# MoE dispatch and return path: deeper tile rings, linear per-slot result stores, and a gather by slot in place of the scatter by token

A Trainium2 kernel in raw Bass, reviewed for correctness before it was run.

## The reference

~~~python
import numpy as np
import jax
import jax.numpy as jnp
def _softmax(x, axis=-1):
    return jax.nn.softmax(x, axis=axis)
def _gelu(x):
    return jax.nn.gelu(x, approximate=True)
def _silu(x):
    return jax.nn.silu(x)
def _sigmoid(x):
    return jax.nn.sigmoid(x)
def _layernorm(x, axis=-1, eps=1e-05):
    m = jnp.mean(x, axis=axis, keepdims=True)
    v = jnp.var(x, axis=axis, keepdims=True)
    return (x - m) / jnp.sqrt(v + eps)
def _scatter_add(tgt, idx, src, axis=0):
    return tgt.at[idx].add(src)
def _segment_sum(src, seg, n):
    return jax.ops.segment_sum(src, seg, n)
kernel_name = 'mk_macaron_d1_jaxref_r8_032874'
def setup_inputs(seed: int=0):
    np.random.seed(seed)
    _w = jnp.asarray
    def _L0_attn_setup():
        import jax, jax.numpy as jnp
        import numpy as np
        BATCH, SEQ, D_MODEL, N_HEADS, D_HEAD = (2, 256, 256, 16, 128)
        ATTN_SCALE = np.sqrt(D_HEAD).astype(np.float32)
        IGNORE = jnp.float32(-100000.0)
        key = jax.random.key(seed)
        ks = jax.random.split(key, 5)
        init = 1.0 / np.sqrt(D_MODEL)
        return {'x': jax.random.normal(ks[0], (BATCH, SEQ, D_MODEL), jnp.float32), 'W_Q': jax.random.normal(ks[1], (N_HEADS, D_MODEL, D_HEAD), jnp.float32) * init, 'W_K': jax.random.normal(ks[2], (N_HEADS, D_MODEL, D_HEAD), jnp.float32) * init, 'W_V': jax.random.normal(ks[3], (N_HEADS, D_MODEL, D_HEAD), jnp.float32) * init, 'W_O': jax.random.normal(ks[4], (N_HEADS, D_HEAD, D_MODEL), jnp.float32) * init, 'b_Q': jnp.zeros((N_HEADS, D_HEAD), jnp.float32), 'b_K': jnp.zeros((N_HEADS, D_HEAD), jnp.float32), 'b_V': jnp.zeros((N_HEADS, D_HEAD), jnp.float32), 'b_O': jnp.zeros((D_MODEL,), jnp.float32)}
    _L0_attn_in = _L0_attn_setup()
    def _L0_ffn_setup():
        import jax, jax.numpy as jnp
        import numpy as np
        H = 256
        E = 8
        TOP_K = 2
        I_MOE = 176
        I_SH = 704
        BS, NT = (2, 64)
        key = jax.random.key(seed)
        ks = jax.random.split(key, 7)
        s = lambda d: (1.0 / np.sqrt(d)).astype(np.float32)
        return {'hidden_states': jax.random.normal(ks[0], (BS, NT, H), jnp.float32), 'gate_w': jax.random.normal(ks[1], (E, H), jnp.float32) * s(H), 'w1': jax.random.normal(ks[2], (E, 2 * I_MOE, H), jnp.float32) * s(H), 'w2': jax.random.normal(ks[3], (E, H, I_MOE), jnp.float32) * s(I_MOE), 'shared_gate_up_w': jax.random.normal(ks[4], (2 * I_SH, H), jnp.float32) * s(H), 'shared_down_w': jax.random.normal(ks[5], (H, I_SH), jnp.float32) * s(I_SH), 'shared_gate_w': jax.random.normal(ks[6], (1, H), jnp.float32) * s(H)}
    _L0_ffn_in = _L0_ffn_setup()
    _d = {'L0_attn_x': _L0_attn_in['x'], 'L0_attn_W_Q': _L0_attn_in['W_Q'], 'L0_attn_W_K': _L0_attn_in['W_K'], 'L0_attn_W_V': _L0_attn_in['W_V'], 'L0_attn_W_O': _L0_attn_in['W_O'], 'L0_attn_b_Q': _L0_attn_in['b_Q'], 'L0_attn_b_K': _L0_attn_in['b_K'], 'L0_attn_b_V': _L0_attn_in['b_V'], 'L0_attn_b_O': _L0_attn_in['b_O'], 'L0_ffn_gate_w': _L0_ffn_in['gate_w'], 'L0_ffn_w1': _L0_ffn_in['w1'], 'L0_ffn_w2': _L0_ffn_in['w2'], 'L0_ffn_shared_gate_up_w': _L0_ffn_in['shared_gate_up_w'], 'L0_ffn_shared_down_w': _L0_ffn_in['shared_down_w'], 'L0_ffn_shared_gate_w': _L0_ffn_in['shared_gate_w']}
    _x0 = _d['L0_attn_x']
    _d['L0_attn_x'] = jax.random.normal(jax.random.fold_in(jax.random.key(seed), 1), (4, 256, 256), dtype=_x0.dtype)
    del _x0
    return _d
def reference(L0_attn_x, L0_attn_W_Q, L0_attn_W_K, L0_attn_W_V, L0_attn_W_O, L0_attn_b_Q, L0_attn_b_K, L0_attn_b_V, L0_attn_b_O, L0_ffn_gate_w, L0_ffn_w1, L0_ffn_w2, L0_ffn_shared_gate_up_w, L0_ffn_shared_down_w, L0_ffn_shared_gate_w):
    def _L0_attn_ref(x, W_Q, W_K, W_V, W_O, b_Q, b_K, b_V, b_O):
        import jax, jax.numpy as jnp
        import numpy as np
        BATCH, SEQ, D_MODEL, N_HEADS, D_HEAD = (2, 256, 256, 16, 128)
        ATTN_SCALE = np.sqrt(D_HEAD).astype(np.float32)
        IGNORE = jnp.float32(-100000.0)
        q = jnp.einsum('bpd,hde->bphe', x, W_Q) + b_Q
        k = jnp.einsum('bpd,hde->bphe', x, W_K) + b_K
        v = jnp.einsum('bpd,hde->bphe', x, W_V) + b_V
        scores = jnp.einsum('bqhe,bkhe->bhqk', q, k) / ATTN_SCALE
        S = x.shape[1]
        causal = jnp.tril(jnp.ones((S, S), bool))
        scores = jnp.where(causal, scores, IGNORE)
        attn = jax.nn.softmax(scores, axis=-1)
        z = jnp.einsum('bkhe,bhqk->bqhe', v, attn)
        out = jnp.einsum('bqhe,hed->bqd', z, W_O) + b_O
        return out
    def _L0_ffn_ref(hidden_states, gate_w, w1, w2, shared_gate_up_w, shared_down_w, shared_gate_w):
        import jax, jax.numpy as jnp
        import numpy as np
        H = 256
        E = 8
        TOP_K = 2
        I_MOE = 176
        I_SH = 704
        BS, NT = (2, 64)
        bs, nt, h = hidden_states.shape
        x = hidden_states.reshape(-1, h)
        T = x.shape[0]
        gu = x @ shared_gate_up_w.T
        g, u = jnp.split(gu, 2, axis=-1)
        shared = jax.nn.silu(g) * u @ shared_down_w.T
        shared = jax.nn.sigmoid(x @ shared_gate_w.T) * shared
        logits = x @ gate_w.T
        probs = jax.nn.softmax(logits.astype(jnp.float32), axis=-1)
        top_w, top_i = jax.lax.top_k(probs, TOP_K)
        top_w = top_w / jnp.sum(top_w, axis=-1, keepdims=True)
        combine = jnp.zeros((T, E), top_w.dtype).at[jnp.arange(T)[:, None], top_i].set(top_w)
        gu_e = jnp.einsum('th,eih->tei', x, w1)
        ge, ue = jnp.split(gu_e, 2, axis=-1)
        he = jax.nn.silu(ge) * ue
        ye = jnp.einsum('tei,ehi->teh', he, w2)
        out = jnp.einsum('teh,te->th', ye, combine.astype(x.dtype)) + shared
        return out.reshape(bs, nt, h)
    x = L0_attn_x
    x = x + 0.5 * _L0_ffn_ref(_layernorm(x, axis=-1), L0_ffn_gate_w, L0_ffn_w1, L0_ffn_w2, L0_ffn_shared_gate_up_w, L0_ffn_shared_down_w, L0_ffn_shared_gate_w)
    x = x + _L0_attn_ref(_layernorm(x, axis=-1), L0_attn_W_Q, L0_attn_W_K, L0_attn_W_V, L0_attn_W_O, L0_attn_b_Q, L0_attn_b_K, L0_attn_b_V, L0_attn_b_O)
    x = x + 0.5 * _L0_ffn_ref(_layernorm(x, axis=-1), L0_ffn_gate_w, L0_ffn_w1, L0_ffn_w2, L0_ffn_shared_gate_up_w, L0_ffn_shared_down_w, L0_ffn_shared_gate_w)
    return x
_drawn_inputs = setup_inputs
def setup_inputs(seed=0):
    import zlib
    import numpy as np
    out = dict(_drawn_inputs(seed))
    spreads = {'L0_attn_b_Q': (0.0, 0.1),
     'L0_attn_b_K': (0.0, 0.1),
     'L0_attn_b_V': (0.0, 0.1),
     'L0_attn_b_O': (0.0, 0.1)}
    factors = {}
    for name, (base, spread) in spreads.items():
        noise = np.random.default_rng([zlib.crc32(name.encode()), seed]).standard_normal(out[name].shape)
        drawn = base * np.exp(spread * noise) if base else spread * noise
        out[name] = jnp.asarray(drawn.astype(out[name].dtype))
    for name, factor in factors.items():
        out[name] = (out[name] * factor).astype(out[name].dtype)
    return out
~~~

## The kernel before

This version passed the check below.

Parts that the change does not touch are left out, as marked.

~~~python
import numpy as np
import concourse.bass as bass
from concourse import mybir
from contextlib import ExitStack
FP32 = mybir.dt.float32
FP32R = mybir.dt.float32r
BF16 = mybir.dt.bfloat16
I32 = mybir.dt.int32
ALU = mybir.AluOpType
ACT = mybir.ActivationFunctionType
AX = mybir.AxisListType
P = 128
BATCH, SEQ, D = 4, 256, 256
TOK = BATCH * SEQ
NT = TOK // P
KD = D // P
HALF = 512
NE = 8
TOP_K = 2
IM = 176
IC = IM // 2
ISH = 704
SC = -(-ISH // P)
LASTW = ISH - (SC - 1) * P
assert 2 * LASTW == P
CH = 2 * KD * P
WGU = 2 * KD * ISH
STW = 3 * D
NG = NE + 1
NH, DH = 16, 128
NP = NH // 2
NM = TOP_K * NT + NE - 1
VOID = -(-NM // NT) * NT
AHEAD = 2
INV_AT = 5
ADDS = (0, 0, 0, 1, 1, 1)
WARM = (24, 7, 8, 16, 8, 14)
STEPS = 6
OUT_LAG = 6
NST = 4
EPS = 1e-5
IGNORE = -100000.0
BIG = 3.0e38
INV_SCALE = 1.0 / float(np.sqrt(np.float32(DH)))
POOL_JOBS_FIRST = (1, 4, 5, 6, 7, 8, 9, 10, 11)
POOL_JOBS_SECOND = (0, 1, 2, 3, 4, 5)
POOL_LATE = (13, 15, 17, 19)
CUTS_FIRST = (3, 4, 6, 8, 10, 12, 19, 23)
CUTS_SECOND = (0, 1, 2, 4, 5, 6, 7, 8)
XN_OUT = (1, 3)
R1 = 8
C_ID = 0
C_DESC = C_ID + P
C_M128 = C_DESC + NE
C_LT = C_M128 + NT
C_MI = C_LT + NE * NE
C_MP = C_MI + NM
C_P = C_MP + NM
C_J = C_P + 1
C_VOID = C_J + TOP_K * NT
C_EPS = C_VOID + NM
C_NH = C_EPS + NT
C_ZERO = C_NH + NT
C_U = C_ZERO + 1
C_ONE = C_U + P
C_COL = C_ONE + P
C_MASK = C_COL + P
C_N = C_MASK + 3 * P
# ... lines 69 to 90 left out
    return c
def macaron(nc, x_in, consts, wgate, wgu, wd, w1, w2, wqkv, wo, bqkv, bo, out):
    ctx = ExitStack()
    with ctx:
        def sbuf(name, shape, dt=FP32, stack=ctx):
            return stack.enter_context(nc.sbuf_tensor(name, shape, dt))
        def sem(name):
            return ctx.enter_context(nc.semaphore(name))
        xd = nc.dram_tensor("x_normed", (TOK, D), FP32, kind="Internal").ap()
        yd = nc.dram_tensor("y_by_token", (VOID * P + TOP_K * TOK, D), FP32, kind="Internal").ap()
        cst = sbuf("cst", [P, C_N])
        x_res = sbuf("x_res", [P, NT, D])
        xn = sbuf("xn", [P, NT, D])
        xT_h = sbuf("xT_h", [P, KD, TOK], FP32R)
        xT_l = sbuf("xT_l", [P, KD, TOK], FP32R)
        wg_h = sbuf("wg_h", [P, KD, P], FP32R)
        wg_l = sbuf("wg_l", [P, KD, P], FP32R)
        wgu_h = sbuf("wgu_h", [P, WGU], FP32R)
        wgu_l = sbuf("wgu_l", [P, WGU], FP32R)
# ... lines 110 to 113 left out
        rank_w = sbuf("rank_w", [P, 2, P], BF16)
        stats = sbuf("stats", [P, NT, 6])
        mv = sbuf("mv", [P, NT, 2])
        rstd = sbuf("rstd", [P, NT])
        bank = [ctx.enter_context(nc.psum_tensor(f"bank{b}", [P, HALF], FP32)) for b in range(8)]
        ident = cst[:, C_ID:C_ID + P]
        Y_BUF = (2, 3, 0, 1, 4, 5, 2, 3)
        s_y = [sem(f"s_y{b}") for b in range(6)]
        y_in = [0] * 6
        QKV = 3 * KD * 2 * DH
        area = sbuf("area", [P, NST * STW])
        area_h = sbuf("area_h", [P, 2 * NE * D], FP32R)
        area_l = sbuf("area_l", [P, 2 * NE * D], FP32R)
        assert QKV + 2 * D <= NST * STW and QKV + 2 * TOK + 2 * D <= 2 * NE * D
        w_raw, wo_raw = area[:, 0:QKV], area[:, QKV:QKV + 2 * D]
        bias_all = sbuf("bias_all", [P, 3, NH])
        s_b = sem("a_bias")
        s_wraw = sem("a_wraw")
        s_woraw = sem("a_woraw")
        s_qh = sem("a_wh")
        s_ql = sem("a_wl")
        def attn_w(t, kind):
            if kind == "w":
                return t[:, 0:QKV].rearrange("p (t k e) -> p t k e", t=3, k=KD)
            if kind == "z":
                return t[:, QKV:QKV + 2 * TOK].rearrange("p (h n) -> p h n", h=2)
            return t[:, QKV + 2 * TOK:QKV + 2 * TOK + 2 * D].rearrange("p (h n) -> p h n", h=2)
        def split_matmuls(pe, psum, lhs, rhs, first, last):
            pe.matmul(psum, lhs[0], rhs[0], start=first, stop=False)
            pe.matmul(psum, lhs[0], rhs[1], start=False, stop=False)
            return pe.matmul(psum, lhs[1], rhs[0], start=False, stop=last)
        def keep_warm(pe, b, count):
            for _ in range(count):
                pe.matmul(bank[b][:, 0:2 * P], rank_w[:, 0, :], rank_w[:, :, :].rearrange("p a b -> p (a b)"),
                          start=True, stop=True)
        HT = NT // 2
        def norm_sems(tag):
            return {n: sem(f"{n}_{tag}") for n in ("stats", "mv", "rstd", "xn", "xt", "xth", "xtl")}
        def norm_stats(dve, s, half, loaded=None):
            for j in range(half * HT, (half + 1) * HT):
                if loaded is not None:
                    dve.wait_ge(loaded[j // 2], 16)
                dve.bn_stats(stats[:, j, :], x_res[:, j, :]).then_inc(s["stats"], 1)
            for j in range(half * HT, (half + 1) * HT):
                dve.wait_ge(s["stats"], j + 1)
                dve.bn_aggr(mv[:, j, :], stats[:, j, :]).then_inc(s["mv"], 1)
        def norm_rstd(pool, s, half):
            js = slice(half * HT, (half + 1) * HT)
            pool.wait_ge(s["mv"], (half + 1) * HT)
# ... lines 163 to 165 left out
        def norm_apply(dve, s, half):
            dve.wait_ge(s["rstd"], 2 * half + 2)
            for j in range(half * HT, (half + 1) * HT):
                dve.tensor_scalar(xn[:, j, :], x_res[:, j, :], mv[:, j, 0:1], rstd[:, j:j + 1],
                                  ALU.subtract, ALU.mult).then_inc(s["xn"], 1)
        def norm_turn(pe, s, half, banks):
            pe.wait_ge(s["xn"], (half + 1) * HT)
            for k in range(KD):
                for j in range(HT):
# ... lines 175 to 177 left out
        def norm_high(act, s, half, banks):
            for k in range(KD):
                act.wait_ge(s["xt"], KD * half + k + 1)
                act.activation(xT_h[:, k, half * HALF:(half + 1) * HALF], bank[banks[k]][:, :],
                               ACT.Copy).then_inc(s["xth"], 1)
        def norm_low(dve, s, half, banks):
            cols = slice(half * HALF, (half + 1) * HALF)
# ... lines 185 to 192 left out
        def ffn(tag, first, n, after):
            loc = ExitStack()
            with loc:
# ... lines 196 to 198 left out
                w2_l = area_l[0:IC, :].rearrange("p (e c d) -> p e c d", e=NE, c=2)
                stage = [area[:, b * STW:(b + 1) * STW] for b in range(NST)]
                wg_tile = sb("wg_tile", [P, max(KD * P, TOP_K * NT * NM)])
                wg_raw = wg_tile[:, 0:KD * P]
                tile_hot = wg_tile[:, 0:TOP_K * NT * NM].rearrange("p (a b) -> p a b", b=NM)
                hs = [sb(f"hs{b}", [P, HALF]) for b in range(2)]
                hT_h = sb("hT_h", [P, SC, HALF], FP32R)
                hT_l = sb("hT_l", [P, SC, HALF], FP32R)
                rows = sb("rows", [P, 4, D])
                xe, ye = [[rows[:, a + b, :] for b in range(2)] for a in (0, 2)]
                lgT = xe + ye
                xeT_h = [sb(f"xeT_h{b}", [P, KD * P], FP32R) for b in range(2)]
                xeT_l = [sb(f"xeT_l{b}", [P, KD * P], FP32R) for b in range(2)]
                row_hot = rows[:, :, :].rearrange("p a b -> p (a b)").bitcast(BF16).rearrange("p (a b) -> p a b", b=P)
                assert row_hot.shape[1] == TOK // P * TOP_K
                token_hot = sb("token_hot", [P, TOP_K * NT, 2, NM], BF16)
                slot_row = sb("slot_row", [P, TOP_K * NT], I32)
                slot_tile = sb("slot_tile", [P, TOP_K * NT], I32)
                place = sb("place", [P, NM], I32)
                tok_i = sb("tok_i", [P, NM], I32)
# ... lines 219 to 264 left out
                s_inv = sem(f"s_inv_{tag}")
                s_tok = sem(f"s_tok_{tag}")
                s_up = sem(f"s_up_{tag}")
                s_silu = sem(f"s_silu_{tag}")
                s_hm = sem(f"s_hm_{tag}")
                s_hh = sem(f"s_hh_{tag}")
                s_hl = sem(f"s_hl_{tag}")
                s_dn = sem(f"s_dn_{tag}")
                s_dnv = sem(f"s_dnv_{tag}")
                s_xe = [sem(f"s_xe{b}_{tag}") for b in range(2)]
                s_tx = sem(f"s_tx_{tag}")
                s_txh = sem(f"s_txh_{tag}")
                s_txl = sem(f"s_txl_{tag}")
                s_eu = sem(f"s_eu_{tag}")
                s_es = sem(f"s_es_{tag}")
                s_em = sem(f"s_em_{tag}")
                s_th = sem(f"s_th_{tag}")
                s_thh = sem(f"s_thh_{tag}")
                s_thl = sem(f"s_thl_{tag}")
                s_ed = sem(f"s_ed_{tag}")
                s_ye = sem(f"s_ye_{tag}")
                s_yst = [sem(f"s_yst{b}_{tag}") for b in range(2)]
                s_add = sem(f"s_add_{tag}")
                s_out = None if first else sem("s_out")
                jobs = []
                if first:
                    for c in range(SC - 1):
                        cols = slice(c * CH, (c + 1) * CH if c < SC - 2 else WGU)
                        jobs.append((wgu[:, cols], wgu_h[:, cols], wgu_l[:, cols]))
                    for a in range(0, SC, 3):
                        jobs.append((wd[:, a:a + 3, :], wd_h[:, a:a + 3, :], wd_l[:, a:a + 3, :]))
                    early = len(jobs)
                    for e in range(NE):
                        jobs.append((w1[:, e], w1_h[:, e], w1_l[:, e]))
# ... lines 299 to 305 left out
                def wait_low(eng, q):
                    if lows(q, False):
                        eng.wait_ge(s_wl, lows(q, False))
                    if lows(q, True):
                        eng.wait_ge(s_wlp, lows(q, True))
                def flat(ap):
                    return ap.rearrange("p a b -> p (a b)") if len(ap.shape) == 3 else ap
                def job_high(act, q):
                    src, high, _ = jobs[q]
                    act.wait_ge(s_stage[q % NST], 16 * (q // NST + 1))
                    rows, cols = flat(high).shape
                    act.activation(flat(high), stage[q % NST][0:rows, 0:cols], ACT.Copy).then_inc(s_wh, 1)
                def job_low(eng, q, done):
                    _, high, low = jobs[q]
                    eng.wait_ge(s_wh, q + 1)
                    rows, cols = flat(high).shape
                    eng.tensor_tensor(flat(low), stage[q % NST][0:rows, 0:cols], flat(high).bitcast(FP32),
                                      ALU.subtract).then_inc(done, 1)
                def y_buf(j):
                    b = Y_BUF[j]
                    return xn[:, 2 * b:2 * b + 2, :] if b < 4 else rows[:, 2 * (b - 4):2 * (b - 4) + 2, :]
                def y_count(j):
                    return 16 * (y_in[Y_BUF[j]] + 1 + Y_BUF[:j].count(Y_BUF[j]))
                def pair_added(j):
                    return 2 * TOP_K * (j // 2 + 1)
                cuts = CUTS_FIRST if first else CUTS_SECOND
                before = range(0, cuts[0])
                late_of = [range(a, b) for a, b in zip(cuts, cuts[1:] + (len(jobs),))]
                def attention_high(act, t):
                    if t == 0:
                        act.wait_ge(s_wraw, 16)
                    cols = slice(t * (QKV // 3), (t + 1) * (QKV // 3))
                    act.activation(area_h[:, cols], w_raw[:, cols], ACT.Copy).then_inc(s_qh, 2)
                def attention_low(pool, t):
                    pool.wait_ge(s_qh, 2 * (t + 1))
# ... lines 341 to 348 left out
                def _(sp):
                    if first:
                        xv = x_in.rearrange("(j p) d -> p j d", p=P)
                        def load_x(j):
                            sp.dma_start(x_res[:, j:j + 2, :], xv[:, j:j + 2, :]).then_inc(s_x[j // 2], 16)
                        load_x(0)
                        sp.dma_start(cst[:, 0:C_U], consts[:, 0:C_U]).then_inc(s_cst, 16)
                        load_x(2)
                        sp.dma_start(wg_raw, wgate).then_inc(s_gate_in, 16)
                    for q, (src, high, _) in enumerate(jobs):
                        if q >= NST:
                            wait_low(sp, q - NST)
                        rows, cols = flat(high).shape
                        sp.dma_start(stage[q % NST][0:rows, 0:cols], flat(src)).then_inc(s_stage[q % NST], 16)
                        if first and q == 0:
                            for j in range(HT, NT, 2):
                                load_x(j)
                            sp.dma_start(cst[:, C_U:C_N], consts[:, C_U:C_N]).then_inc(s_cst2, 16)
                        if q in XN_OUT:
                            j = XN_OUT.index(q) * HT
                            sp.wait_ge(n["xn"], j + HT)
                            sp.dma_start(xd.rearrange("(j p) d -> p j d", p=P)[:, j:j + HT, :],
                                         xn[:, j:j + HT, :]).then_inc(s_xd, 16)
                    if after:
                        wait_low(sp, len(jobs) - 1)
                        sp.dma_start(w_raw, wqkv[0]).then_inc(s_wraw, 16)
                        sp.dma_start(bias_all[:, :, :], bqkv).then_inc(s_b, 16)
                        sp.dma_start(wo_raw, wo[0]).then_inc(s_woraw, 16)
                    sp.wait_ge(s_yst[0], 16 * ((NM + 1) // 2))
                    sp.wait_ge(s_yst[1], 16 * (NM // 2))
                    for j in range(NT):
                        if Y_BUF[j] in Y_BUF[:j]:
                            sp.wait_ge(s_add, pair_added(Y_BUF.index(Y_BUF[j])))
                        sp.dma_start(y_buf(j), yd[VOID * P:, :].rearrange("(t j p) d -> j p t d", t=TOP_K, p=P)[j]
                                     ).then_inc(s_y[Y_BUF[j]], 16)
                    if not first:
                        ov = out.rearrange("(j p) d -> p j d", p=P)
                        for j in range(NT):
                            sp.wait_ge(s_add, pair_added(j))
                            sp.wait_ge(s_dnv, j + 1)
                            sp.dma_start(ov[:, j, :], x_res[:, j, :]).then_inc(s_out, 16)
                        sp.wait_ge(s_out, 16 * NT)
                @block.gpsimd
                def _(pool):
                    if first:
                        pool.wait_ge(s_cst, 16)
                        norm_rstd(pool, n, 0)
                    norm_rstd(pool, n, 1)
                    late_lows = POOL_LATE if first else ()
                    for q in sorted(by_pool - set(late_lows)):
                        job_low(pool, q, s_wlp)
                    pool.wait_ge(s_xd, 32)
                    pool.wait_ge(s_tok, 1)
                    def gather(m):
                        if m >= 2:
                            pool.wait_ge(s_tx, m - 1)
                        pool.indirect_dma_start(
                            xe[m % 2], None, xd,
                            bass.IndirectOffsetOnAxis(ap=tok_i[:, m:m + 1], axis=0)).then_inc(s_xe[m % 2], 16)
                    def scatter(m):
                        pool.wait_ge(s_ye, m + 1)
                        pool.indirect_dma_start(
                            yd, bass.IndirectOffsetOnAxis(ap=place[:, m:m + 1], axis=0),
                            ye[m % 2], None).then_inc(s_yst[m % 2], 16)
                    for m in range(NM + OUT_LAG):
                        if m == 2:
                            for q in late_lows:
                                job_low(pool, q, s_wlp)
                        if m < NM:
                            gather(m)
                        if m >= OUT_LAG:
                            scatter(m - OUT_LAG)
                    if after:
                        for t in range(3):
                            attention_low(pool, t)
                        norm_rstd(pool, after, 0)
                @block.scalar
                def _(act):
                    if first:
                        act.wait_ge(s_gate_in, 16)
                        act.activation(flat(wg_h[:, :, :]), wg_raw, ACT.Copy).then_inc(s_gh, 1)
                        job_high(act, 0)
                        norm_high(act, n, 0, (0, 1))
                        for q in before[1:]:
                            job_high(act, q)
                    def logits_out(half):
                        act.wait_ge(s_lgt, half + 1)
                        for a in range(2):
                            act.activation(lgT[2 * half + a][0:NG, :], bank[6][0:NG, a * D:(a + 1) * D],
                                           ACT.Copy).then_inc(s_lgt_sb, 1)
                    def shared_silu(c):
                        act.wait_ge(s_up, c + 1)
# ... lines 441 to 449 left out
                    def shared_high(c):
                        act.wait_ge(s_hm, c + 1)
                        w = width(c)
                        if c == SC:
                            act.wait_ge(s_dn, NT // 2)
                        act.activation(hT_h[0:w, c % SC, :], hs[c % 2][0:w, :], ACT.Copy).then_inc(s_hh, 1)
                    def tile_high(m, b):
                        act.wait_ge(s_tx, m + 1)
                        act.activation(xeT_h[b][:, :], bank[b][:, 0:KD * P], ACT.Copy).then_inc(s_txh, 1)
                    def gate_exps():
                        act.wait_ge(s_route, R1)
# ... lines 461 to 482 left out
                    for c in range(SC, SC + AHEAD):
# ... lines 484 to 486 left out
                        if c == SC + AHEAD - 1:
                            tile_high(0, 0)
                        shared_high(c)
                    def inner_high(m, b):
                        act.wait_ge(s_th, m + 1)
                        act.activation(heT_h[b][:, :], bank[4 + b][0:IC, 0:2 * P], ACT.Copy).then_inc(s_thh, 1)
                    def inner_silu(m, b):
                        act.wait_ge(s_eu, m + 1)
                        act.activation(he[b][:, :], bank[2 + b][:, 0:IM], ACT.Silu).then_inc(s_es, 1)
                    def tile_out(m, q, b, guard=True):
                        act.wait_ge(s_ed, m + 1)
                        if guard:
                            act.wait_ge(s_yst[b], 16 * q)
                        act.activation(ye[b][:, :], bank[6 + b][:, 0:D], ACT.Copy).then_inc(s_ye, 1)
                    def step(m, q, b, guard=True):
                        tile_high(m + 1, 1 - b)
                        inner_silu(m, b)
                        inner_high(m - 1, 1 - b)
                        tile_out(m - 2, q - 1, b, guard)
                    tile_high(1, 1)
                    inner_silu(0, 0)
                    tile_high(2, 0)
                    inner_silu(1, 1)
                    inner_high(0, 0)
                    step(2, 1, 0, False)
                    step(3, 1, 1, False)
                    with act.Fori(2, NM // 2) as i:
                        step(2 * i, i, 0)
                        step(2 * i + 1, i, 1)
                    m = NM - 1
                    inner_silu(m, 0)
                    inner_high(m - 1, 1)
                    tile_out(m - 2, m // 2 - 1, 0)
                    inner_high(m, 0)
                    tile_out(m - 1, m // 2 - 1, 1)
                    tile_out(m, m // 2, 0)
                    if after:
                        for t in range(3):
                            attention_high(act, t)
                    for c in range(SC + AHEAD, 2 * SC):
                        shared_silu(c)
                        shared_high(c)
                    if after:
                        norm_high(act, after, 0, (4, 5))
                @block.vector
                def _(dve):
                    steps = [0]
                    def link(ins):
                        steps[0] += 1
                        ins.then_inc(s_route, 1)
                        dve.wait_ge(s_route, steps[0])
                    def wide(ap):
                        return ap.unsqueeze(2).to_broadcast([P, NT, NE])
                    desc = cst[:, C_DESC:C_DESC + NE].unsqueeze(1).to_broadcast([P, NT, NE])
# ... lines 541 to 573 left out
                    def slots():
# ... lines 575 to 591 left out
                        dve.tensor_reduce(slot_f[:, :], sel[:, :, :, :].rearrange("p t a b -> p (t a) b"),
                                          op=ALU.add, axis=AX.X).then_inc(s_route, 1)
                        steps[0] += 1
                        dve.wait_ge(s_route, steps[0])
                        dve.tensor_copy(slot_i[:, :], slot_f[:, :]).then_inc(s_slot, 1)
                        dve.wait_ge(s_slot, 1)
                        copies = [P, TOP_K * NT, NM]
                        dve.tensor_scalar(slot_tile[:, :], slot_i[:, :], -P, None, ALU.bitwise_and).then_inc(s_slot, 1)
                        dve.tensor_scalar(slot_row[:, :], slot_i[:, :], P - 1, None, ALU.bitwise_and).then_inc(s_slot, 1)
                        dve.wait_ge(s_slot, 2)
                        link(dve.tensor_tensor(tile_hot[:, :, :], slot_tile[:, :].unsqueeze(2).to_broadcast(copies),
# ... lines 603 to 719 left out
                    def add(h):
                        a, t = divmod(h, TOP_K)
                        for j in (2 * a, 2 * a + 1):
                            if t == 0:
                                dve.wait_ge(s_y[Y_BUF[j]], y_count(j))
                            else:
                                dve.wait_ge(s_add, pair_added(j) - 4 + j % 2 + 1)
                            w = gates_r[:, 0, j:j + 1] if t == 0 else cw2[:, j:j + 1]
                            dve.scalar_tensor_tensor(x_res[:, j, :], y_buf(j)[:, t, :], w, x_res[:, j, :],
                                                     ALU.mult, ALU.add).then_inc(s_add, 1)
                    dve.wait_ge(s_dnv, NT // 2)
                    added = 0
# ... lines 732 to 741 left out
                    if after:
                        dve.wait_ge(s_add, NT)
                        norm_stats(dve, after, 0)
                    dve.wait_ge(s_dnv, NT // 2 + 2)
# ... lines 746 to 749 left out
                    for h in range(NT // 2 + TOP_K, NT):
                        add(h)
                    dve.wait_ge(s_add, TOP_K * NT)
                    for j in (NT - 2, NT - 1):
                        shared_out(j)
# ... lines 755 to 757 left out
                def _(pe):
# ... lines 759 to 823 left out
                    shared_up(2)
                    pe.wait_ge(s_rw, 2 if first else 1)
                    pe.wait_ge(s_assigned, 1)
                    pe.matmul(bank[5][:, 0:(NT + 1) * NE], rank_w[:, 0, :],
# ... lines 828 to 839 left out
                                                 token_hot[:, q, :, :].rearrange("p a b -> p (a b)"),
                                                 start=q == 0, stop=q == TOP_K * NT - 1)
                            last.then_inc(s_inv, 1)
                    if first:
                        wait_low(pe, early - 1)
                    shared_up(SC)
                    shared_down(0)
                    for c in range(SC + 1, SC + AHEAD):
                        shared_up(c)
                    def tile_in(m, q, b):
                        pe.wait_ge(s_xe[b], 16 * (q + 1))
                        for k in range(KD):
                            last = pe.transpose(bank[b][:, k * P:(k + 1) * P], xe[b][:, k * P:(k + 1) * P], ident)
                        last.then_inc(s_tx, 1)
                    e_up, e_turn, e_down = [pe.alloc_register(f"e_{x}_{tag}") for x in ("up", "turn", "down")]
                    def expert(reg):
                        return pe.snap(reg, min_val=0, max_val=NE - 1)
                    def next_experts(m):
                        pe.reg_mov(e_down, e_turn)
                        pe.reg_mov(e_turn, e_up)
                        pe.reg_load(e_up, tile_e[0:1, bass.ds(m, 1)])
                    def up(m, b):
# ... lines 862 to 870 left out
                    def inner_turn(m, b):
# ... lines 872 to 875 left out
                        last.then_inc(s_th, 1)
                    def down(m, b, guard=True, more=True):
                        e = expert(e_down)
                        pe.wait_ge(s_thh, m + 1)
                        pe.wait_ge(s_thl, m + 1)
                        if guard:
                            pe.wait_ge(s_ye, m - 1)
                        for c in range(2):
                            part = slice(c * P, (c + 1) * P)
                            last = split_matmuls(pe, bank[6 + b][:, 0:D],
                                                 (heT_h[b][:, part], heT_l[b][:, part]),
                                                 (w2_h[:, e, c, :], w2_l[:, e, c, :]), c == 0, c == 1)
                            if c == 0 and more:
                                next_experts(m + 3)
                        last.then_inc(s_ed, 1)
                    def step(m, q, b, guard=True):
                        tile_in(m + 1, q + b, 1 - b)
                        up(m, b)
                        inner_turn(m - 1, 1 - b)
                        down(m - 2, b, guard)
                    assert AHEAD == 2
                    pe.wait_ge(s_hm, SC + AHEAD - 1)
                    tile_in(0, 0, 0)
                    tile_in(1, 0, 1)
                    pe.wait_ge(s_hm, SC + AHEAD)
                    if first:
                        keep_warm(pe, 5, WARM[2])
                        pe.wait_ge(s_wh, early + NE)
                        wait_low(pe, early + NE - 1)
                    pe.wait_ge(s_expert, 1)
                    pe.wait_ge(s_dnv, NT // 2)
                    for reg in (e_up, e_turn):
                        pe.reg_load(reg, tile_e[0:1, 0:1])
                    up(0, 0)
                    next_experts(1)
                    tile_in(2, 1, 0)
                    up(1, 1)
                    next_experts(2)
                    inner_turn(0, 0)
                    pe.wait_ge(s_wh, len(jobs))
                    wait_low(pe, len(jobs) - 1)
                    step(2, 1, 0, False)
                    step(3, 1, 1, False)
                    assert (NM - 5) % STEPS == 0
                    with pe.Fori(0, (NM - 5) // STEPS) as i:
                        for k in range(STEPS):
                            step(STEPS * i + 4 + k, STEPS // 2 * i + 2 + k // 2, k % 2)
                    m = NM - 1
                    up(m, 0)
                    inner_turn(m - 1, 1)
                    down(m - 2, 0, more=False)
                    next_experts(m)
                    inner_turn(m, 0)
                    down(m - 1, 1, more=False)
                    next_experts(m)
                    down(m, 0, more=False)
                    for c in range(SC + AHEAD, 2 * SC):
                        shared_up(c)
                    pe.wait_ge(s_ye, NM)
                    shared_down(1)
                    if after:
# ... lines 937 to 941 left out
        def attention():
            loc = ExitStack()
            with loc:
# ... lines 945 to 952 left out
                NS = 5
# ... lines 954 to 979 left out
                U = 2 * BATCH
                PROJ = 12
                ORDER = ("A0 A1 O3 A2 A3 V0 S0 V1 S1 B0 S2 B1 S3 T0 B2 M0 T1 B3 M1 T2 V2 S4 M2 S5 "
                         "T3 V3 M3 S6 O0 T4 S7 M4 T5 O1 M5 T6 M6 T7 O2 M7").split()
                ACT_ORDER = ("A0 A2 V0 E0 E1 B0 E2 T0 E3 B2 Z0 T1 Z1 T2 V2 Z2 E4 T3 E5 Z3 T4 E6 Z4 T5 E7 Z5 "
                             "T6 Z6 T7 Z7").split()
                DVE_ORDER = ("A1 O3 A3 K0 V1 K1 R0 K2 B1 R1 K3 R2 L0 R3 B3 L1 K4 L2 K5 R4 V3 L3 K6 R5 K7 O0 L4 R6 "
                             "O1 L5 R7 L6 O2 L7").split()
                BANKED = [item for item in ORDER if item[0] in "ABVO"]
                BANK = {item: at % 2 for at, item in enumerate(BANKED)}
                ON_ACT = [item for item in ACT_ORDER if item[0] in "ABV"]
                ON_DVE = [item for item in DVE_ORDER if item[0] in "ABV"]
                PROJECTED = [item for item in ORDER if item[0] in "ABV"]
                ZB = (2, 7)
# ... lines 994 to 997 left out
                @block.sync
                def _(sp):
                    sp.dma_start(bo_sb[:, :], bo.partition_broadcast(P)).then_inc(s_bo, 16)
                    with sp.Fori(1, NP) as i:
                        sp.wait_ge(s_ql, 2 * i)
                        sp.dma_start(w_raw, wqkv[i]).then_inc(s_wraw, 16)
                        sp.wait_ge(s_wol, i)
                        sp.dma_start(wo_raw, wo[i]).then_inc(s_woraw, 16)
                PIECE = QKV // 6
                SPLIT_AFTER = (1, 2, 3, 7)
# ... lines 1008 to 1061 left out
                def _(act):
                    def proj(i, item):
                        act.wait_ge(s_proj, PROJ * i + PROJECTED.index(item) + 1)
                        src = bank[BANK[item]][:, :]
                        x = int(item[1])
                        if item[0] == "V":
                            act.activation(proj_out(item), src, ACT.Copy).then_inc(s_pa, 1)
                        else:
                            act.activation(proj_out(item), src, ACT.Identity,
# ... lines 1071 to 1077 left out
                    def turned(i, u):
                        act.wait_ge(s_pt, U * i + u + 1)
                        act.activation(pT[u % 2][:, :], bank[5 + u % 2][:, 0:3 * P], ACT.Copy).then_inc(s_ptv, 1)
                    def z_high(i, u):
                        bt, h = unit(u)
# ... lines 1083 to 1100 left out
                def _(dve):
# ... lines 1102 to 1105 left out
                    def proj(i, item):
                        dve.wait_ge(s_proj, PROJ * i + PROJECTED.index(item) + 1)
                        src = bank[BANK[item]][:, :]
                        x = int(item[1])
# ... lines 1110 to 1114 left out
                    def masked(i, u):
# ... lines 1116 to 1121 left out
                        for t, cols in ((0, slice(0, P)), (1, slice(P, 3 * P))):
                            dve.tensor_reduce(mn[:, b, t:t + 1], s[b][:, cols], op=ALU.min,
                                              axis=AX.X).then_inc(s_mn, 1)
                    def recip(i, u):
                        b = u % NS
# ... lines 1127 to 1135 left out
                    def added(i, bt):
                        dve.wait_ge(s_o, BATCH * i + bt + 1)
                        r = x_res[:, 2 * bt:2 * bt + 2, :].rearrange("p a b -> p (a b)")
                        dve.tensor_tensor(r, r, bank[BANK[f"O{bt}"]][:, :], ALU.add).then_inc(s_ov, 1)
                    def body(i, fresh=False, last=False):
                        dve.wait_ge(s_bp, i + 1)
                        for item in DVE_ORDER:
# ... lines 1143 to 1162 left out
                    def next_bias(i):
                        dve.wait_ge(s_zl, U * (i + 1))
                        dve.tensor_copy(bias[:, :, :], bias_all[:, :, bass.ds(2 * i + 2, 2)]).then_inc(s_bp, 1)
                    body(0, True)
                    next_bias(0)
# ... lines 1168 to 1175 left out
                def _(pe):
                    def bank_free(i, item, fresh):
# ... lines 1178 to 1186 left out
                        elif prior in ON_ACT:
                            pe.wait_ge(s_pa, (PROJ // 2) * pair + ON_ACT.index(prior) + 1)
                        else:
                            pe.wait_ge(s_pv, (PROJ // 2) * pair + ON_DVE.index(prior) + 1)
                    def projected(i, *items):
                        pe.wait_ge(s_pa, (PROJ // 2) * i + max(ON_ACT.index(x) + 1 for x in items if x in ON_ACT))
                        pe.wait_ge(s_pv, (PROJ // 2) * i + max(ON_DVE.index(x) + 1 for x in items if x in ON_DVE))
                    def proj(i, item, fresh):
                        kind, x = item[0], int(item[1])
# ... lines 1196 to 1212 left out
                    def scores(i, u):
# ... lines 1214 to 1224 left out
                        pe.matmul(b[:, P:3 * P], q[:, t0 + P:t0 + 2 * P], k[:, t0:t0 + 2 * P],
                                  start=True, stop=True).then_inc(s_sc, 1)
                    def turn(i, u):
                        pe.wait_ge(s_p, 2 * (U * i + u + 1))
# ... lines 1229 to 1234 left out
                    def mix(i, u):
                        bt, h = unit(u)
                        pe.wait_ge(s_ptv, U * i + u + 1)
                        if h == 0:
                            item = f"V{bt}"
                            if item in ON_ACT:
                                pe.wait_ge(s_pa, (PROJ // 2) * i + ON_ACT.index(item) + 1)
                            else:
                                pe.wait_ge(s_pv, (PROJ // 2) * i + ON_DVE.index(item) + 1)
# ... lines 1244 to 1294 left out
def kernel(**inputs):
# ... lines 1296 to 1326 left out
    for name, arr in arrays.items():
        arr = np.ascontiguousarray(arr)
        ins[f"in_{name}"] = arr
        aps[name] = nc.dram_tensor(f"in_{name}", arr.shape, mybir.dt.from_np(arr.dtype), kind="ExternalInput").ap()
    aps["out"] = nc.dram_tensor("out_0", (TOK, D), FP32, kind="ExternalOutput").ap()
# ... lines 1332 to 1335 left out
~~~

## The change

The change takes the result scatter off the GPSIMD queue. Each expert tile is stored contiguously by the sync engine into `y_by_slot`, and GPSIMD later gathers each token's two rows with `slot_i`. Input and output tiles move from two-deep buffers to six-deep rings, placed in the idle `xn` and in `rows`, so gathers run ahead and ACT rarely waits for a store. The ring semaphores become kernel-wide and are counted across both FFN passes by `ring_uses`.

~~~diff
--- before.py
+++ after.py
@@ -32,12 +32,13 @@
 NM = TOP_K * NT + NE - 1
 VOID = -(-NM // NT) * NT
 AHEAD = 2
 INV_AT = 5
-ADDS = (0, 0, 0, 1, 1, 1)
+ADDS = (0, 0, 0, 0, 1, 1)
 WARM = (24, 7, 8, 16, 8, 14)
 STEPS = 6
-OUT_LAG = 6
+XR = 6
+YR = 6
 NST = 4
 EPS = 1e-5
 IGNORE = -100000.0
 BIG = 3.0e38
@@ -96,9 +97,9 @@
             return stack.enter_context(nc.sbuf_tensor(name, shape, dt))
         def sem(name):
             return ctx.enter_context(nc.semaphore(name))
         xd = nc.dram_tensor("x_normed", (TOK, D), FP32, kind="Internal").ap()
-        yd = nc.dram_tensor("y_by_token", (VOID * P + TOP_K * TOK, D), FP32, kind="Internal").ap()
+        yd = nc.dram_tensor("y_by_slot", (NM * P, D), FP32, kind="Internal").ap()
         cst = sbuf("cst", [P, C_N])
         x_res = sbuf("x_res", [P, NT, D])
         xn = sbuf("xn", [P, NT, D])
         xT_h = sbuf("xT_h", [P, KD, TOK], FP32R)
@@ -119,8 +120,10 @@
         ident = cst[:, C_ID:C_ID + P]
         Y_BUF = (2, 3, 0, 1, 4, 5, 2, 3)
         s_y = [sem(f"s_y{b}") for b in range(6)]
         y_in = [0] * 6
+        s_xe = [sem(f"s_xe{b}") for b in range(XR)]
+        s_yst = [sem(f"s_yst{b}") for b in range(YR)]
         QKV = 3 * KD * 2 * DH
         area = sbuf("area", [P, NST * STW])
         area_h = sbuf("area_h", [P, 2 * NE * D], FP32R)
         area_l = sbuf("area_l", [P, 2 * NE * D], FP32R)
@@ -204,10 +207,12 @@
                 hs = [sb(f"hs{b}", [P, HALF]) for b in range(2)]
                 hT_h = sb("hT_h", [P, SC, HALF], FP32R)
                 hT_l = sb("hT_l", [P, SC, HALF], FP32R)
                 rows = sb("rows", [P, 4, D])
-                xe, ye = [[rows[:, a + b, :] for b in range(2)] for a in (0, 2)]
-                lgT = xe + ye
+                lgT = [rows[:, a, :] for a in range(4)]
+                xe = [xn[:, b, :] for b in range(XR)]
+                ye = lgT + [xn[:, b, :] for b in range(XR, NT)]
+                assert len(ye) == YR
                 xeT_h = [sb(f"xeT_h{b}", [P, KD * P], FP32R) for b in range(2)]
                 xeT_l = [sb(f"xeT_l{b}", [P, KD * P], FP32R) for b in range(2)]
                 row_hot = rows[:, :, :].rearrange("p a b -> p (a b)").bitcast(BF16).rearrange("p (a b) -> p a b", b=P)
                 assert row_hot.shape[1] == TOK // P * TOP_K
@@ -270,9 +275,8 @@
                 s_hh = sem(f"s_hh_{tag}")
                 s_hl = sem(f"s_hl_{tag}")
                 s_dn = sem(f"s_dn_{tag}")
                 s_dnv = sem(f"s_dnv_{tag}")
-                s_xe = [sem(f"s_xe{b}_{tag}") for b in range(2)]
                 s_tx = sem(f"s_tx_{tag}")
                 s_txh = sem(f"s_txh_{tag}")
                 s_txl = sem(f"s_txl_{tag}")
                 s_eu = sem(f"s_eu_{tag}")
@@ -282,11 +286,12 @@
                 s_thh = sem(f"s_thh_{tag}")
                 s_thl = sem(f"s_thl_{tag}")
                 s_ed = sem(f"s_ed_{tag}")
                 s_ye = sem(f"s_ye_{tag}")
-                s_yst = [sem(f"s_yst{b}_{tag}") for b in range(2)]
                 s_add = sem(f"s_add_{tag}")
                 s_out = None if first else sem("s_out")
+                def ring_uses(m, depth):
+                    return (0 if first else -(-(NM - m % depth) // depth)) + m // depth
                 jobs = []
                 if first:
                     for c in range(SC - 1):
                         cols = slice(c * CH, (c + 1) * CH if c < SC - 2 else WGU)
@@ -324,9 +329,9 @@
                 def y_buf(j):
                     b = Y_BUF[j]
                     return xn[:, 2 * b:2 * b + 2, :] if b < 4 else rows[:, 2 * (b - 4):2 * (b - 4) + 2, :]
                 def y_count(j):
-                    return 16 * (y_in[Y_BUF[j]] + 1 + Y_BUF[:j].count(Y_BUF[j]))
+                    return 16 * TOP_K * (y_in[Y_BUF[j]] + 1 + Y_BUF[:j].count(Y_BUF[j]))
                 def pair_added(j):
                     return 2 * TOP_K * (j // 2 + 1)
                 cuts = CUTS_FIRST if first else CUTS_SECOND
                 before = range(0, cuts[0])
@@ -373,15 +378,11 @@
                         wait_low(sp, len(jobs) - 1)
                         sp.dma_start(w_raw, wqkv[0]).then_inc(s_wraw, 16)
                         sp.dma_start(bias_all[:, :, :], bqkv).then_inc(s_b, 16)
                         sp.dma_start(wo_raw, wo[0]).then_inc(s_woraw, 16)
-                    sp.wait_ge(s_yst[0], 16 * ((NM + 1) // 2))
-                    sp.wait_ge(s_yst[1], 16 * (NM // 2))
-                    for j in range(NT):
-                        if Y_BUF[j] in Y_BUF[:j]:
-                            sp.wait_ge(s_add, pair_added(Y_BUF.index(Y_BUF[j])))
-                        sp.dma_start(y_buf(j), yd[VOID * P:, :].rearrange("(t j p) d -> j p t d", t=TOP_K, p=P)[j]
-                                     ).then_inc(s_y[Y_BUF[j]], 16)
+                    for m in range(NM):
+                        sp.wait_ge(s_ye, m + 1)
+                        sp.dma_start(yd[m * P:(m + 1) * P, :], ye[m % YR]).then_inc(s_yst[m % YR], 16)
                     if not first:
                         ov = out.rearrange("(j p) d -> p j d", p=P)
                         for j in range(NT):
                             sp.wait_ge(s_add, pair_added(j))
@@ -399,30 +400,33 @@
                         job_low(pool, q, s_wlp)
                     pool.wait_ge(s_xd, 32)
                     pool.wait_ge(s_tok, 1)
                     def gather(m):
-                        if m >= 2:
-                            pool.wait_ge(s_tx, m - 1)
+                        if m >= XR:
+                            pool.wait_ge(s_tx, m - XR + 1)
                         pool.indirect_dma_start(
-                            xe[m % 2], None, xd,
-                            bass.IndirectOffsetOnAxis(ap=tok_i[:, m:m + 1], axis=0)).then_inc(s_xe[m % 2], 16)
-                    def scatter(m):
-                        pool.wait_ge(s_ye, m + 1)
-                        pool.indirect_dma_start(
-                            yd, bass.IndirectOffsetOnAxis(ap=place[:, m:m + 1], axis=0),
-                            ye[m % 2], None).then_inc(s_yst[m % 2], 16)
-                    for m in range(NM + OUT_LAG):
+                            xe[m % XR], None, xd,
+                            bass.IndirectOffsetOnAxis(ap=tok_i[:, m:m + 1], axis=0)).then_inc(s_xe[m % XR], 16)
+                    for m in range(NM):
                         if m == 2:
                             for q in late_lows:
                                 job_low(pool, q, s_wlp)
-                        if m < NM:
-                            gather(m)
-                        if m >= OUT_LAG:
-                            scatter(m - OUT_LAG)
+                        gather(m)
                     if after:
                         for t in range(3):
                             attention_low(pool, t)
-                        norm_rstd(pool, after, 0)
+                    for b in range(YR):
+                        pool.wait_ge(s_yst[b], 16 * ring_uses(b + (NM - 1 - b) // YR * YR, YR) + 16)
+                    for j in range(NT):
+                        if after and j == NT - 2:
+                            norm_rstd(pool, after, 0)
+                        if Y_BUF[j] in Y_BUF[:j]:
+                            pool.wait_ge(s_add, pair_added(Y_BUF.index(Y_BUF[j])))
+                        for t in range(TOP_K):
+                            pool.indirect_dma_start(
+                                y_buf(j)[:, t, :], None, yd,
+                                bass.IndirectOffsetOnAxis(ap=slot_i[:, t * NT + j:t * NT + j + 1], axis=0)
+                                ).then_inc(s_y[Y_BUF[j]], 16)
                 @block.scalar
                 def _(act):
                     if first:
                         act.wait_ge(s_gate_in, 16)
@@ -492,35 +496,22 @@
                         act.activation(heT_h[b][:, :], bank[4 + b][0:IC, 0:2 * P], ACT.Copy).then_inc(s_thh, 1)
                     def inner_silu(m, b):
                         act.wait_ge(s_eu, m + 1)
                         act.activation(he[b][:, :], bank[2 + b][:, 0:IM], ACT.Silu).then_inc(s_es, 1)
-                    def tile_out(m, q, b, guard=True):
+                    def tile_out(m, b):
                         act.wait_ge(s_ed, m + 1)
-                        if guard:
-                            act.wait_ge(s_yst[b], 16 * q)
-                        act.activation(ye[b][:, :], bank[6 + b][:, 0:D], ACT.Copy).then_inc(s_ye, 1)
-                    def step(m, q, b, guard=True):
-                        tile_high(m + 1, 1 - b)
-                        inner_silu(m, b)
-                        inner_high(m - 1, 1 - b)
-                        tile_out(m - 2, q - 1, b, guard)
-                    tile_high(1, 1)
-                    inner_silu(0, 0)
-                    tile_high(2, 0)
-                    inner_silu(1, 1)
-                    inner_high(0, 0)
-                    step(2, 1, 0, False)
-                    step(3, 1, 1, False)
-                    with act.Fori(2, NM // 2) as i:
-                        step(2 * i, i, 0)
-                        step(2 * i + 1, i, 1)
-                    m = NM - 1
-                    inner_silu(m, 0)
-                    inner_high(m - 1, 1)
-                    tile_out(m - 2, m // 2 - 1, 0)
-                    inner_high(m, 0)
-                    tile_out(m - 1, m // 2 - 1, 1)
-                    tile_out(m, m // 2, 0)
+                        if m >= YR:
+                            act.wait_ge(s_yst[m % YR], 16 * ring_uses(m, YR))
+                        act.activation(ye[m % YR][:, :], bank[6 + b][:, 0:D], ACT.Copy).then_inc(s_ye, 1)
+                    for m in range(NM + 2):
+                        if 0 < m + 1 < NM:
+                            tile_high(m + 1, (m + 1) % 2)
+                        if m < NM:
+                            inner_silu(m, m % 2)
+                        if 0 < m <= NM:
+                            inner_high(m - 1, (m - 1) % 2)
+                        if m >= 2:
+                            tile_out(m - 2, m % 2)
                     if after:
                         for t in range(3):
                             attention_high(act, t)
                     for c in range(SC + AHEAD, 2 * SC):
@@ -845,12 +836,13 @@
                     shared_up(SC)
                     shared_down(0)
                     for c in range(SC + 1, SC + AHEAD):
                         shared_up(c)
-                    def tile_in(m, q, b):
-                        pe.wait_ge(s_xe[b], 16 * (q + 1))
+                    def tile_in(r, b, q=0):
+                        pe.wait_ge(s_xe[r % XR], 16 * (ring_uses(r, XR) + q + 1))
                         for k in range(KD):
-                            last = pe.transpose(bank[b][:, k * P:(k + 1) * P], xe[b][:, k * P:(k + 1) * P], ident)
+                            last = pe.transpose(bank[b][:, k * P:(k + 1) * P],
+                                                xe[r % XR][:, k * P:(k + 1) * P], ident)
                         last.then_inc(s_tx, 1)
                     e_up, e_turn, e_down = [pe.alloc_register(f"e_{x}_{tag}") for x in ("up", "turn", "down")]
                     def expert(reg):
                         return pe.snap(reg, min_val=0, max_val=NE - 1)
@@ -887,17 +879,17 @@
                                                  (w2_h[:, e, c, :], w2_l[:, e, c, :]), c == 0, c == 1)
                             if c == 0 and more:
                                 next_experts(m + 3)
                         last.then_inc(s_ed, 1)
-                    def step(m, q, b, guard=True):
-                        tile_in(m + 1, q + b, 1 - b)
+                    def step(m, r, b, guard=True, q=0):
+                        tile_in(r + 1, 1 - b, q)
                         up(m, b)
                         inner_turn(m - 1, 1 - b)
                         down(m - 2, b, guard)
                     assert AHEAD == 2
                     pe.wait_ge(s_hm, SC + AHEAD - 1)
-                    tile_in(0, 0, 0)
-                    tile_in(1, 0, 1)
+                    tile_in(0, 0)
+                    tile_in(1, 1)
                     pe.wait_ge(s_hm, SC + AHEAD)
                     if first:
                         keep_warm(pe, 5, WARM[2])
                         pe.wait_ge(s_wh, early + NE)
@@ -907,20 +899,20 @@
                     for reg in (e_up, e_turn):
                         pe.reg_load(reg, tile_e[0:1, 0:1])
                     up(0, 0)
                     next_experts(1)
-                    tile_in(2, 1, 0)
+                    tile_in(2, 0)
                     up(1, 1)
                     next_experts(2)
                     inner_turn(0, 0)
                     pe.wait_ge(s_wh, len(jobs))
                     wait_low(pe, len(jobs) - 1)
-                    step(2, 1, 0, False)
-                    step(3, 1, 1, False)
-                    assert (NM - 5) % STEPS == 0
+                    step(2, 2, 0, False)
+                    step(3, 3, 1, False)
+                    assert (NM - 5) % STEPS == 0 and STEPS == XR
                     with pe.Fori(0, (NM - 5) // STEPS) as i:
                         for k in range(STEPS):
-                            step(STEPS * i + 4 + k, STEPS // 2 * i + 2 + k // 2, k % 2)
+                            step(STEPS * i + 4 + k, 4 + k, k % 2, q=i)
                     m = NM - 1
                     up(m, 0)
                     inner_turn(m - 1, 1)
                     down(m - 2, 0, more=False)
~~~

## The check

The check is the build for the chip, then a run in the instruction-level simulator with its race detector on. The run must end, and the outputs must be finite and agree with the reference within bounds. The ways it can end:

A. it passes
B. a data race: two accesses to the same memory (SBUF, PSUM or DRAM) that nothing orders, a PSUM bank conflict among them
C. a semaphore race: a wait that different increments can meet, or an increment or clear that is not ordered with a wait and can change what the wait sees
D. deadlock or hang: instructions wait on each other for ever, whether the build finds the cycle, the simulator stops, or the run times out
E. NaN or inf turns up in an output or on the way
F. wrong values: finite, but they differ from the reference by more than the check allows
G. a read of memory that was never written or still holds another tile's data, or an access out of bounds
H. the build refuses the kernel: no space, an operand or instruction that the hardware rules do not allow, or a check of the builder such as low-precision accumulation
I. the chip stops the program with an error

## The review, before the run

Constants: NM = 23, XR = YR = STEPS = 6, NT = 8.

**Input ring.** `xe` is `xn[0..5]`.
- Before the first gather, `xn` is read by the `xd` store and by the PE turns. Pool waits `s_xd` 32 and `s_tok` 1. The token table comes from PE's inverse matmuls, which follow the turns, so both readers are ordered.
- `gather(m)` for m >= 6 waits `s_tx >= m - 5`, which is `tile_in(m-6)` done. Only one gather is therefore in flight per `s_xe[b]`.
- In the PE loop the tile is 6i+5+k and the static index is `r+1 = 5+k`. At k=0 the wait is 16(i+1) on buffer 5. At k=1 it is 16(i+2) on buffer 0. The last trip (i=2, k=5) reads tile 22 from buffer 4 and waits 64, its fourth use. All are right.
- In the second pass the base is 4 for buffers 0 to 4 and 3 for buffer 5, which matches 23 tiles.

**Output ring.** `ye` is `rows[0..3]` plus `xn[6..7]`.
- `rows` was `lgT` and `row_hot`, both consumed by PE before any `s_ed`. `xn[6..7]` is ordered by the chain `s_xd`, gather, `tile_in`, `s_ed`.
- `tile_out(6)` waits 16 in the first pass and 64+16 = 80 in the second.
- Store m+6 cannot be issued before store m has landed, because ACT's wait sits between them. No wait mixes two increments.
- Pool's final waits are 64 for b = 0..4 and 48 for b = 5, plus the base. They cover all 23 stores.

**ACT unrolling.** The range to NM+2 gives `tile_high` 1..22, `inner_silu` 0..22, `inner_high` 0..22 and `tile_out` 0..22, in the old order. PSUM bank parities are unchanged, and PE's `s_ye` guard on banks 6 and 7 still holds.

**Return gather.**
- `yd[m*P:(m+1)*P, :]` puts partition p at row mP+p. `slot_tile` and `slot_row` split the slot in that same way. All 2944 rows are written, so no indexed row is unwritten or out of range.
- `slot_i` columns come from `"p t a b -> p (t a) b"`, so `t * NT + j` is the right column. DVE writes it before `s_tok`, which pool has already waited on.
- Two gathers each add 16 to `s_y`, and `y_count` now carries `16 * TOP_K`. DVE needs all 32 before the t=0 add, and t=1 follows it.
- Buffers 2 and 3 are reused at j = 6, 7 only after `s_add` reaches 4, which is j = 0, 1 with both t.
- Destinations in `xn` and `rows` are free: every store has landed, which implies every `tile_in` is done.

**Deadlock.**
- - SP waits at most for all lows before its stores, but PE already needs all lows before `down(0)`. ACT's wait at `tile_out(6)` can therefore be met.
- In the first pass pool's `attention_low` needs `attention_high`. That follows the last `tile_out` and needs `w_raw`, which SP issues before the stores.
- `norm_rstd(pool, after, 0)` stands before j = 6. It needs the adds for j = 0..3, whose gathers are already issued. DVE's `norm_apply` does not need j = 6, 7 first.
- - If DVE blocks in `add`, shared work is delayed, but pool waits on none of it before the gathers for j = 0 to 5.

**Across passes.** The second pass rewrites `yd` only after DVE has consumed every first-pass gather. `norm_apply` for the first attention half writes `xn[0..3]`, whose y buffers belong to j = 2, 3 and are already added.

**Numerics and builder.** The order of adds and the gates are unchanged. No SBUF is added, and semaphores grow by four net. `ring_uses(...) + q + 1` puts an integer to the left of a loop value; `16 * q` already worked from the left.

**Least trusted.** The left-out declaration of `slot_i` deserves the least trust: its storage must now survive to the end of the pass and be 32-bit. Next is the left-out loop that uses `ADDS`, whose sum falls from 3 to 2. The old sum was already below the four adds needed before `norm_stats`, so a remainder loop most likely exists. The semaphore budget is the third unseen item.

Chances: A 82%, B 5%, C 2%, D 3%, E 1%, F 3%, G 1%, H 3%, I 0%.

Forecast: A.

## The result

The version passed the check. It also gave the right result on a Trainium2 chip.

## Why

**Input ring.** `xe` is `xn[0..5]`. `gather(m)` waits `s_tx >= m - XR + 1`, so the tile that last used the buffer has been transposed and at most one gather is in flight per `s_xe[b]`.

PE waits `16 * (ring_uses(r, XR) + q + 1)`. In the loop, k = 0 reads buffer 5 and waits 16(i+1). k = 1 reads buffer 0 and waits 16(i+2), because `m // depth` has become 1. The third trip (i = 2) ends at k = 5 with tile 22, buffer 4, wait 64. This works because `STEPS == XR` is asserted: each trip advances every buffer by one use.

**Two passes on one set of semaphores.** In the second pass `ring_uses` adds 4 for buffers 0 to 4 and 3 for buffer 5, the split of 23 tiles over six buffers. Without that base, first-pass increments would already satisfy the second pass's early waits, and PE could transpose before the gather landed. A base of 4 for buffer 5 would leave PE waiting for an increment that never comes (not run).

**Output ring.** From tile 6 on, ACT waits `16 * ring_uses(m, YR)` before overwriting `ye[m % YR]`. SP issues store m only after `s_ye` reaches m + 1. ACT's wait for the previous store on that semaphore therefore stands between two stores, and no wait can be met by a mixture of them.

**DRAM store to DRAM gather.** A token's slot may lie in any tile, so every store must land before any gather from `yd`. Pool waits for 64 on five `s_yst` semaphores and 48 on the sixth, plus the second pass's base. The Trainium skill's page "DMA: Bandwidth & Descriptors" says that a DMA reading another's output needs that completion wait, whatever queue is used. The same waits free `rows` and `xn`: a landed store of tile 22 follows every `tile_in`.

**Two gathers per `s_y` wait.** The two gathers for each j each add 16 to one semaphore, and `y_count` became `16 * TOP_K * ...`. With the old factor, increments from either gather could meet DVE's wait (not run). Buffers 2 and 3 are gathered into again only after `s_add` reaches 4, which is both rows of j = 0 and 1.

**Pool order.** The gathers for j = 0 to 5 come first on pool, then `norm_rstd(pool, after, 0)`, then j = 6 and 7. On DVE, `norm_stats` stands behind `dve.wait_ge(s_add, NT)`, which the adds for j = 0 to 3 satisfy. Had `norm_rstd` stood before the gather for j = 3 on pool, pool would have waited for DVE's statistics while DVE waited for that gather: a deadlock (not run).

**Indices and coverage.** Store m fills rows 128m to 128m + 127, matching the mask by `-P` and `P - 1` that splits `slot_i`. All 2944 rows are written. The reduction's `"p t a b -> p (t a) b"` makes column `t * NT + j` the right one. Swapping the order of t and j to `j * TOP_K + t` would have kept the run finite and fetched other tokens' rows (not run).

**ACT.** The unrolled loop emits the old sequence of calls, including the old tail, so bank parity and PE's `s_ye` guard did not change.

**Not settled.** The declaration of `slot_i`, the update of `y_in` and the loop that uses `ADDS` are left out; the pass shows only that they fit. No run drops one of these waits, so which waits are strictly needed is reasoned from the code.

## On a chip

A simulator pass with its race detector does not by itself show the order in which DMA engines finish on silicon, and here both gathers of a token are in flight on one `s_y`; the Trainium skill's page "DMA: Bandwidth & Descriptors" says that only a DMA's full 16 means that all its data has landed, so the wait for 32 more, the whole total of the two gathers, cannot pass on part of them. The reported chip run gave the right result. Nothing shown gives its speed.

## The review in hindsight

The forecast was right. Two steps carried it. One was counting the rings with numbers in both passes ("the base is 4 for buffers 0 to 4 and 3 for buffer 5"). The other was seeing that store m+6 "cannot be issued before store m has landed", which closes both the buffer reuse and the mixed-increment question of the output ring.

The place of `norm_rstd` between the gathers was also worked out from what DVE needs, and that settles the likeliest deadlock.

One step was weaker than it reads: "`16 * q` already worked from the left" is evidence for multiplication, while the new line adds an integer on the left of a loop value. No printed line of the old kernel shows that form. The build accepting it is what settles it.

The three unseen items were rightly named as least trusted, and the pass shows that they hold.

## What to carry to other kernels

When per-pass semaphores become kernel-wide, recompute each wait's base per buffer, because a tile count that is no multiple of the ring depth gives unequal bases. When a ring's index is static inside a hardware loop, check that the trip advances every buffer by a whole number of uses. When scattered writes become linear writes and a later gather, wait for every store's full count before the first gather, scale the consumer's count by the number of gathers it covers, and check that no further gather on that semaphore can be issued before that count is met. When work is moved onto an in-order queue, check what each wait already on that queue needs from the work now placed behind it.
